# A change to a kernel

A Trainium2 kernel in raw Bass. Each change is traced through the code before it is run; then its result is given, and at the end why.

## The inputs

From the reference program:

~~~python
kernel_name = 'mk_lm_tower_d1_tok_ids512_r4_a87ce0'
~~~

The reference program's inputs, by name, type and shape:

~~~text
x: int32 [16, 128]
L0_tok_emb_2: float32 [25000, 128]
L0_tok_emb_3: float32 [25000, 128]
L0_tok_emb_4: float32 [25000, 128]
L0_tok_proj_w: float32 [128, 384]
L0_tok_proj_b: float32 [128]
L0_attn_Wq: float32 [128, 128]
L0_attn_bq: float32 [128]
L0_attn_Wk: float32 [128, 128]
L0_attn_bk: float32 [128]
L0_attn_Wv: float32 [128, 128]
L0_attn_bv: float32 [128]
L0_attn_Wo: float32 [128, 128]
L0_attn_bo: float32 [128]
L0_ffn_gate_weight: float32 [1, 128, 8]
L0_ffn_experts: float32 [8, 128, 128]
~~~

## The kernel

This version passes the check below. Parts that the changes do not touch are left out, as marked.

~~~python
from contextlib import ExitStack
import concourse.bass as bass
from concourse import mybir
F32 = mybir.dt.float32
BF16 = mybir.dt.bfloat16
F16 = mybir.dt.float16
I32 = mybir.dt.int32
U32 = mybir.dt.uint32
ALU = mybir.AluOpType
ACT = mybir.ActivationFunctionType
AX = mybir.AxisListType
P = 128
T, S, D = 16, 128, 128
H = 8
HD = D // H
NG = 3
VOCAB = 25000
E = 8
CAP = S // E
SUPER = 4
TPS = 4
SPT = P // T
SPS = SPT * TPS
SINKHORN_ITERS = 8
LN_EPS = 1e-5
GATE_EPS = 1e-6
ROUND = float(3 * 2 ** 22)
NO_ROW = float(2 ** 20)
UP = 64.0
WINDOW = 4
W_PROJ = 0
W_V = W_PROJ + NG * D
W_O = W_V + D
W_Q = W_O + D
W_K = W_Q + D
W_GATE = W_K + D
W_BIAS = W_GATE + E
W_ALL = W_BIAS + 4
C_IDENT = 0
C_GROUP = C_IDENT + P
C_COS = C_GROUP + 8
C_SIN = C_COS + T
C_ALL_OF_ROW = C_SIN + T
C_ROW_OF = C_ALL_OF_ROW + P
C_LATER = C_ROW_OF + T
C_SLOT = C_LATER + P
C_ALL = C_SLOT + CAP
class Chain:
    def __init__(self, eng, sem, per=0):
        self.eng, self.sem, self.per, self.n = eng, sem, per, 0
    def begin(self):
        self.n = 0
    def step(self, ins, k=0):
        self.n += 1
        ins.then_inc(self.sem, 1)
        self.eng.wait_ge(self.sem, k * self.per + self.n)
def wait_freed(eng, sem, count):
    if not (isinstance(count, int) and count == 0):
        eng.wait_ge(sem, count)
def lm_layer(nc, x_win, emb_2, emb_3, emb_4, weights, experts, bias_rows, consts, rope, pick, edge, out):
    with ExitStack() as ctx:
        def sb(name, shape, dt=F32):
            return ctx.enter_context(nc.sbuf_tensor(name, shape, dt))
        def sem(name):
            return ctx.enter_context(nc.semaphore(name))
        def halves(name, shape):
            return [sb(name + "_hi", shape, F16), sb(name + "_lo", shape, F16)]
# ... lines 68 to 95 left out
        QT = sb("QT", [P, 2, SPS, T], F16)
        KT = halves("KT", [P, SPS, T])
        V1 = halves("V1", [P, TPS, H, HD + 1])
        Qx = sb("Qx", [P, 2, SPS, H, T], F16)
        smax = sb("smax", [P, SPS])
        prob = sb("prob", [P, SPS, T])
        PT = sb("PT", [P, 2, TPS * H, T], F16)
# ... lines 103 to 107 left out
        x2 = sb("x2", [P, TPS, D])
        x2T = halves("x2T", [P, T, S])
# ... lines 110 to 115 left out
        KA = sb("KA", [P, P])
        KAT = sb("KAT", [P, P])
        R = sb("R", [P, T])
# ... lines 119 to 124 left out
        G = sb("G", [P, P])
# ... lines 126 to 141 left out
        bank = [ctx.enter_context(nc.psum_tensor(f"bank{n}", [P, 512], F32)) for n in range(8)]
        PV, HX, QB, KB, VB, SB, PB = (0, 1), 2, 3, 4, 5, 6, 7
        EMBT = (*PV, QB, KB)
        h2_dram = nc.dram_tensor("h2_scratch", (S * T, D), F32, kind="Internal").ap()
        x2_dram = nc.dram_tensor("x2_scratch", (S * T, D), F32, kind="Internal").ap()
        ident = c_sb[:, C_IDENT:C_IDENT + P]
        group = c_sb[:, C_GROUP:C_GROUP + 8]
# ... lines 149 to 168 left out
        q_hi, k_hi, v_hi, q_lo, k_lo, v_lo = (sem(n) for n in ("q_hi", "k_hi", "v_hi", "q_lo", "k_lo", "v_lo"))
        qx_v, qx_a = sem("qx_v"), sem("qx_a")
        scores_done, shifted, probs_ready = sem("scores_done"), sem("shifted"), sem("probs_ready")
        PT_done, PT_hi, PT_lo, px_v, px_a = (sem(n) for n in ("PT_done", "PT_hi", "PT_lo", "px_v", "px_a"))
        pv_done, attn_ready, attnT_done, attnT_hi, attnT_lo = (
            sem(n) for n in ("pv_done", "attn_ready", "attnT_done", "attnT_hi", "attnT_lo"))
        wo_done, h2_ready, x2_ready, x2_ready_a, x2T_done, x2T_hi, x2T_lo = (
            sem(n) for n in ("wo_done", "h2_ready", "x2_ready", "x2_ready_a", "x2T_done", "x2T_hi", "x2T_lo"))
# ... lines 177 to 183 left out
            sem(n) for n in ("scaled_ready", "rowsumB_done", "top_step", "m_ready", "later_done"))
        slot_ready, wg_ready, slotT_done, onehot_ready = (
            sem(n) for n in ("slot_ready", "wg_ready", "slotT_done", "onehot_ready"))
        xg_done, xg_hi, xg_lo, ohT_done, ohT_copied = (
            sem(n) for n in ("xg_done", "xg_hi", "xg_lo", "ohT_done", "ohT_copied"))
        yT_done, yT_copied, y_done, y_hi, y_lo, scat_done, res_ready = (
            sem(n) for n in ("yT_done", "yT_copied", "y_done", "y_hi", "y_lo", "scat_done", "res_ready"))
        gate_ready, split_done, out_stored = sem("gate_ready"), sem("split_done"), sem("out_stored")
        MASKS_V = 6
        LN_TILES_V = 2
        LN_H, LN_H2, LN_BOTH = slice(0, TPS), slice(TPS, 2 * TPS), slice(0, 2 * TPS)
        CHUNK = 4
        NCH = T // CHUNK
        Y_BANK = (4, 2)
        block = ctx.enter_context(nc.Block())
        @block.sync
        def _(sp):
            sp.dma_start(xi[:, :, :], x_win).then_inc(x_in, 16)
            sp.dma_start(edge_sb[:, :, :], edge).then_inc(x_in, 16)
# ... lines 203 to 209 left out
            with sp.Fori(0, SUPER) as k:
                rows = bass.ds(k * (TPS * P), TPS * P)
                sp.wait_ge(h2_ready, k + 1)
                sp.dma_start(h2_dram[rows, :].rearrange("(i p) d -> p i d", p=P), h2[:, :, :]).then_inc(h2_stored, 16)
                sp.wait_ge(x2_ready, k + 1)
                sp.wait_ge(x2_ready_a, k + 1)
                sp.dma_start(x2_dram[rows, :].rearrange("(i p) d -> p i d", p=P), x2[:, :, :]).then_inc(x2_stored, 16)
            sp.wait_ge(x2_stored, 16 * SUPER)
            sp.dma_start(x2s[:, :, :], x2_dram.rearrange("(s t) d -> s t d", t=T)).then_inc(x2s_in, 16)
            sp.wait_ge(h2_stored, 16 * SUPER)
            sp.dma_start(h2s[:, :, :], h2_dram.rearrange("(s t) d -> s t d", t=T)).then_inc(h2s_in, 16)
            for c in range(NCH):
# ... lines 222 to 226 left out
        def _(pool):
            tables = (emb_2, emb_3, emb_4)
            def gather(k):
# ... lines 230 to 232 left out
                for i, n in order:
# ... lines 234 to 241 left out
                    pool.indirect_dma_start(
                        emb[:, i, n, :], None, tables[n],
                        bass.IndirectOffsetOnAxis(ap=idx_all[:, tile, n:n + 1], axis=0),
                        bounds_check=VOCAB - 1, oob_is_err=False).then_inc(gathered[i], 16)
            def add_bo(k):
                pool.wait_ge(h_ready, k + 1)
                pool.tensor_tensor(hb[:, k * TPS:(k + 1) * TPS, :], h[:, :, :],
                                   brow[:, 2:3, :].to_broadcast([P, TPS, D]), ALU.add).then_inc(hb_done, 1)
# ... lines 250 to 263 left out
        def _(act):
            def guess_rstd(n, cols):
                act.wait_ge(var_ready, n + 1)
                act.activation(log_var[:, cols], var_eps[:, cols], ACT.Ln).then_inc(ln_log, 1)
                act.wait_ge(ln_log, n + 1)
                act.activation(rstd0[:, cols], log_var[:, cols], ACT.Exp, scale=-0.5).then_inc(rstd0_ready, 1)
            def apply(n, cols, src, dst, ready):
                act.wait_ge(shift_ready, n + 1)
                for i in range(LN_TILES_V, TPS):
                    at = cols.start + i
                    ins = act.activation(dst[:, i, :], src[:, i, :], ACT.Identity, bias=shift_by[:, at:at + 1],
                                         scale=rstd[:, at:at + 1])
                ins.then_inc(ready, 1)
            def apply_h2(n, k):
                wait_freed(act, x2_stored, k * 16)
                apply(n, LN_H2, h2, x2, x2_ready_a)
            def embed(k, tiles):
                for i in tiles:
                    act.wait_ge(embT_done, k * TPS + i + 1)
                    if not (isinstance(k, int) and k == 0):
                        act.wait_ge(proj_done, (k - 1) * TPS + i + 1)
                    act.activation(embT[0][:, i, :], bank[EMBT[i]][:, 0:NG * D], ACT.Copy).then_inc(embT_hi, 1)
            def copy_h(k):
                act.wait_ge(proj_done, TPS * (k + 1))
                wait_freed(act, hb_done, k)
                act.activation(h[:, :, :], bank[HX][:, :].rearrange("p (i d) -> p i d", d=D), ACT.Copy,
                               scale=1 / UP).then_inc(h_ready, 1)
            def copy_xnT(k):
                act.wait_ge(xnT_done, k + 1)
                wait_freed(act, v_done, k)
                act.activation(xnT[0][:, :, :], bank[HX][:, :].rearrange("p (s t) -> p s t", t=T),
                               ACT.Copy).then_inc(xnT_hi, 1)
            def take_q(k):
                act.wait_ge(q_done, k + 1)
                wait_freed(act, qx_v, k)
                act.activation(QT[:, 0, :, :].rearrange("p s t -> p t s"), bank[QB][:, :].rearrange("p (t s) -> p t s", t=T),
                               ACT.Copy).then_inc(q_hi, 1)
            def take_k(k):
                act.wait_ge(k_done, k + 1)
                wait_freed(act, scores_done, k)
                act.activation(KT[0][:, :, :].rearrange("p s t -> p t s"), bank[KB][:, :].rearrange("p (t s) -> p t s", t=T),
                               ACT.Copy).then_inc(k_hi, 1)
            def mask_q(k):
                act.wait_ge(q_lo, k + 1)
                for g in range(MASKS_V, H):
                    ins = act.activation(Qx[:, :, :, g, :], QT[:, :, :, :], ACT.Copy, scale=group[:, g:g + 1])
                ins.then_inc(qx_a, 1)
            def take_v(k):
                act.wait_ge(v_done, k + 1)
                wait_freed(act, pv_done, k)
                act.activation(V1[0][:, :, :, 0:HD], bank[VB][:, :].rearrange("p (i g d) -> p i g d", i=TPS, d=HD),
                               ACT.Copy).then_inc(v_hi, 1)
            def exps(k):
                act.wait_ge(shifted, k + 1)
                act.activation(prob[:, :, :], prob[:, :, :], ACT.Exp, scale=1 / UP ** 2).then_inc(probs_ready, 1)
            def take_p(k):
                act.wait_ge(PT_done, k + 1)
                wait_freed(act, px_v, k)
                act.activation(PT[:, 0, :, :], bank[PB][:, :].rearrange("p (a t) -> p a t", t=T), ACT.Copy).then_inc(PT_hi, 1)
            def mask_p(k):
                act.wait_ge(PT_lo, k + 1)
                for g in range(MASKS_V, SPT):
                    ins = act.activation(Px[:, :, :, g, :], PT[:, :, :, :], ACT.Copy, scale=group[:, g:g + 1])
                ins.then_inc(px_a, 1)
            def copy_attnT(k):
                act.wait_ge(attnT_done, k + 1)
                act.activation(attnT[0][:, :, :], bank[SB][:, :].rearrange("p (i d) -> p i d", d=D),
                               ACT.Copy).then_inc(attnT_hi, 1)
            def copy_x2T(k):
                act.wait_ge(x2T_done, k + 1)
                dst = x2T[0][:, :, k * SPS:(k + 1) * SPS] if isinstance(k, int) else x2T[0][:, :, bass.ds(k * SPS, SPS)]
                act.activation(dst.rearrange("p t s -> p s t"), bank[VB][:, :].rearrange("p (s t) -> p s t", t=T),
                               ACT.Copy).then_inc(x2T_hi, 1)
            act.preload_act_table_set("natural_log_exp_and_others")
            act.wait_ge(w_in, 16)
            act.activation(w_h[0][:, :], w_sb[:, 0:W_BIAS], ACT.Copy, scale=UP).then_inc(w_hi, 1)
            act.wait_ge(brow_in, 16)
            act.activation(brow_h[0][:, :, :], brow[:, :, :], ACT.Copy, scale=UP).then_inc(w_hi, 1)
            def take_rope(n, j):
                act.wait_ge(rope_mm, 4 * n + j + 1)
                act.activation((wq_rot, wk_rot)[n][0][:, :, 32 * j:32 * j + 32],
                               bank[4 + j][:, :].rearrange("p (t c) -> p t c", c=32), ACT.Copy,
                               scale=HD ** -0.5 if n == 0 else 1.0).then_inc(rope_hi, 1)
            for j in range(4):
                take_rope(0, j)
            act.wait_ge(brotT_done, 1)
            act.activation(b_rotT[0][0:2 * T, :], bank[VB][0:2 * T, 0:D], ACT.Copy).then_inc(brotT_hi, 1)
            embed(0, range(TPS))
            copy_h(0)
            take_rope(1, 0)
            guess_rstd(0, LN_H)
            take_rope(1, 1)
            apply(0, LN_H, h, xn, xn_ready_a)
            take_rope(1, 2)
            take_rope(1, 3)
            copy_xnT(0)
            take_q(0)
            take_k(0)
            mask_q(0)
            take_v(0)
            embed(1, range(TPS))
            copy_h(1)
            guess_rstd(1, LN_H)
            exps(0)
            apply(1, LN_H, h, xn, xn_ready_a)
            def supertile(k, before, a_next, emb_next):
                if a_next:
                    copy_xnT(k + 1)
                take_p(k)
                if before:
                    copy_x2T(k - 1)
                mask_p(k)
                if a_next:
                    take_q(k + 1)
                    take_k(k + 1)
                    mask_q(k + 1)
                    take_v(k + 1)
                copy_attnT(k)
                if emb_next:
                    embed(k + 2, range(TPS))
                    copy_h(k + 2)
                guess_rstd(k + 2, LN_BOTH if emb_next else LN_H2)
                if emb_next:
                    apply(k + 2, LN_H, h, xn, xn_ready_a)
                if a_next:
                    exps(k + 1)
                apply_h2(k + 2, k)
            supertile(0, False, True, True)
            with act.Fori(1, SUPER - 2) as k:
                supertile(k, True, True, True)
            act.wait_ge(exp_in, 16)
            act.activation(exp_h[0][:, :, :], exp_sb[:, :, :], ACT.Copy, scale=UP).then_inc(exp_hi, 1)
            supertile(SUPER - 2, True, True, False)
            supertile(SUPER - 1, True, False, False)
            copy_x2T(SUPER - 1)
            act.wait_ge(x2s_in, 16)
            act.activation(x2s_h[0][:, :, :], x2s[:, :, :], ACT.Copy).then_inc(x2s_hi, 1)
            for step in range(NCH + 2):
                if step < NCH:
                    c = step
                    act.wait_ge(xg_done, c + 1)
                    if c >= 2:
                        act.wait_ge(yT_done, c - 1)
                    act.activation(xg[0][:, c % 2, :, :, :].rearrange("p e b j -> p b e j"),
                                   bank[0][:, :].rearrange("p (b e j) -> p b e j", b=CHUNK, e=E), ACT.Copy).then_inc(xg_hi, 1)
                    act.wait_ge(ohT_done, c + 1)
                    act.activation(onehotT[:, c * CHUNK:(c + 1) * CHUNK, :],
                                   bank[6 + c % 2][:, 0:256].bitcast(F16).rearrange("p (b s) -> p b s", b=CHUNK),
                                   ACT.Copy).then_inc(ohT_copied, 1)
                if 1 <= step <= NCH:
                    c = step - 1
                    act.wait_ge(yT_done, c + 1)
                    act.activation(yT[:, c % 2, :, :, :].rearrange("p b e j -> p e b j"),
                                   bank[3][:, :].rearrange("p (e b j) -> p e b j", b=CHUNK, e=E), ACT.Copy).then_inc(yT_copied, 1)
                if 2 <= step:
                    c = step - 2
# ... lines 420 to 422 left out
                    act.activation(y[0][:, c % 2, :, :], bank[Y_BANK[c % 2]][:, :].rearrange("p (b d) -> p b d", b=CHUNK),
                                   ACT.Copy).then_inc(y_hi, 1)
        @block.tensor
        def _(pe):
            def product(dst, w, x, start=True, stop=True):
                pe.matmul(dst, w[0], x[0], start=start, stop=False)
                pe.matmul(dst, w[0], x[1], start=False, stop=False)
                return pe.matmul(dst, w[1], x[0], start=False, stop=stop)
            def bias(dst, n):
                for part in range(2):
                    pe.matmul(dst, mean_of[:, :], brow_h[part][:, n:n + 1, :].to_broadcast([P, TPS, D]),
                              start=(part == 0), stop=False)
            def rope(n, j):
                if n == 1:
                    pe.wait_ge(rope_lo, j + 1)
                rows, w0 = slice(32 * j, 32 * j + 32), (W_Q, W_K)[n]
                product(bank[4 + j][:, :], [w_h[part][rows, w0:w0 + D] for part in range(2)],
                        [rope_h[rows, part, :, :] for part in range(2)]).then_inc(rope_mm, 1)
            def turn(k, i):
                pe.wait_ge(gathered[i], (k + 1) * (16 * NG))
                if i < 2:
                    if not isinstance(k, int) or k > 1:
                        pe.wait_ge(attn_ready, k - 1)
                else:
                    wait_freed(pe, (q_lo, k_lo)[i - 2], k)
                for n in range(NG):
                    ins = pe.transpose(bank[EMBT[i]][:, n * D:(n + 1) * D], emb[:, i, n, :], ident)
                ins.then_inc(embT_done, 1)
            def project(k, i):
                if i == 0:
                    wait_freed(pe, xnT_lo, k)
                    bias(bank[HX][:, :], 0)
                pe.wait_ge(embT_hi, k * TPS + i + 1)
                pe.wait_ge(embT_lo, k * TPS + i + 1)
                for n in range(NG):
                    ins = product(bank[HX][:, i * D:(i + 1) * D],
                                  [embT[part][:, i, n * D:(n + 1) * D] for part in range(2)],
                                  [w_h[part][:, W_PROJ + n * D:W_PROJ + (n + 1) * D] for part in range(2)],
                                  start=False, stop=(i == TPS - 1 and n == NG - 1))
                ins.then_inc(proj_done, 1)
            def transpose_xn(k):
                pe.wait_ge(xn_ready, k + 1)
                pe.wait_ge(xn_ready_a, k + 1)
                for i in range(TPS):
                    ins = pe.transpose(bank[HX][:, i * D:(i + 1) * D], xn[:, i, :], ident)
                ins.then_inc(xnT_done, 1)
            def rotated(n, b, w, done):
                for part in range(2):
                    pe.matmul(bank[b][:, :], b_rotT[part][:, :], pick_sb[:, n, :], start=(part == 0), stop=False)
                for t in range(T):
                    ins = product(bank[b][:, t * SPS:(t + 1) * SPS], [w[part][:, t, :] for part in range(2)],
                                  [xnT[part][:, :, t] for part in range(2)], start=False, stop=(t == T - 1))
                ins.then_inc(done, 1)
            def query_key(k):
                pe.wait_ge(xnT_hi, k + 1)
                pe.wait_ge(xnT_lo, k + 1)
                rotated(0, QB, wq_rot, q_done)
                rotated(1, KB, wk_rot, k_done)
            def value(k):
                wait_freed(pe, v_lo, k)
                if not isinstance(k, int) or k > 1:
                    pe.wait_ge(x2T_hi, k - 1)
                    pe.wait_ge(x2T_lo, k - 1)
                bias(bank[VB][:, :], 1)
                for i in range(TPS):
                    ins = product(bank[VB][:, i * D:(i + 1) * D],
                                  [xnT[part][:, i * SPT:(i + 1) * SPT, :].rearrange("p s t -> p (s t)") for part in range(2)],
                                  [w_h[part][:, W_V:W_V + D] for part in range(2)], start=False, stop=(i == TPS - 1))
                ins.then_inc(v_done, 1)
            def scores(k):
                pe.wait_ge(k_lo, k + 1)
                pe.wait_ge(qx_v, k + 1)
                pe.wait_ge(qx_a, k + 1)
                wait_freed(pe, attnT_lo, k)
                for s in range(SPS):
                    ins = product(bank[SB][:, s * T:(s + 1) * T],
                                  [Qx[:, part, s, :, :].rearrange("p g t -> p (g t)") for part in range(2)],
                                  [KT[part][:, s, :] for part in range(2)])
                ins.then_inc(scores_done, 1)
            def transpose_x2(k):
                pe.wait_ge(x2_ready, k + 1)
                pe.wait_ge(x2_ready_a, k + 1)
                if isinstance(k, int) and k == SUPER - 1:
                    pe.wait_ge(x2T_hi, k)
                    pe.wait_ge(x2T_lo, k)
                else:
                    pe.wait_ge(v_lo, k + 2)
                for i in range(TPS):
                    ins = pe.transpose(bank[VB][:, i * D:(i + 1) * D], x2[:, i, :], ident)
                ins.then_inc(x2T_done, 1)
            def transpose_prob(k):
                pe.wait_ge(probs_ready, k + 1)
                wait_freed(pe, h2_ready, k)
                for i in range(TPS):
                    ins = pe.transpose(bank[PB][:, i * P:(i + 1) * P],
                                       prob[:, i * SPT:(i + 1) * SPT, :].rearrange("p s t -> p (s t)"), ident)
                ins.then_inc(PT_done, 1)
            def weigh_v(k):
                pe.wait_ge(px_v, k + 1)
                pe.wait_ge(px_a, k + 1)
                pe.wait_ge(v_lo, k + 1)
                for i in range(TPS):
                    for g in range(H):
                        at = ((i % 2) * H + g) * (HD + 1)
                        ins = product(bank[PV[i // 2]][:, at:at + HD + 1],
                                      [Px[:, part, i * H + g, :, :].rearrange("p s t -> p (s t)") for part in range(2)],
                                      [V1[part][:, i, g, :] for part in range(2)])
                ins.then_inc(pv_done, 1)
            def transpose_attn(k):
                pe.wait_ge(attn_ready, k + 1)
                for i in range(TPS):
                    ins = pe.transpose(bank[SB][:, i * D:(i + 1) * D], attn[:, i, :], ident)
                ins.then_inc(attnT_done, 1)
            def project_out(k):
                pe.wait_ge(attnT_hi, k + 1)
                pe.wait_ge(attnT_lo, k + 1)
                for i in range(TPS):
                    ins = product(bank[PB][:, i * D:(i + 1) * D], [attnT[part][:, i, :] for part in range(2)],
                                  [w_h[part][:, W_O:W_O + D] for part in range(2)])
                ins.then_inc(wo_done, 1)
            pe.wait_ge(w_lo, 1)
            pe.wait_ge(rope_in, 16)
            for j in range(4):
                rope(0, j)
            pe.wait_ge(c_in, 16)
            pe.wait_ge(setup_done, 1)
            pe.wait_ge(rope_lo, 2)
            pe.transpose(bank[VB][0:2 * T, 0:D], b_rot[:, :, :].rearrange("p n t -> p (n t)"), ident).then_inc(brotT_done, 1)
            pe.wait_ge(w_lo, 2)
            for i in range(TPS):
# ... lines 553 to 558 left out
                rope(1, j)
            transpose_xn(0)
            pe.wait_ge(rope_lo, 8)
            pe.wait_ge(pick_in, 16)
            query_key(0)
            value(0)
            for i in range(TPS):
                turn(1, i)
            scores(0)
            for i in range(TPS):
                project(1, i)
            def supertile(k, before, a_next, emb_next):
                if a_next:
                    transpose_xn(k + 1)
                transpose_prob(k)
                if before:
                    transpose_x2(k - 1)
                if a_next:
                    query_key(k + 1)
                weigh_v(k)
                if a_next:
                    value(k + 1)
                transpose_attn(k)
                if emb_next:
                    for i in range(TPS):
                        turn(k + 2, i)
                project_out(k)
                if emb_next:
                    for i in range(TPS):
                        project(k + 2, i)
                if a_next:
                    scores(k + 1)
            supertile(0, False, True, True)
            with pe.Fori(1, SUPER - 2) as k:
                supertile(k, True, True, True)
            supertile(SUPER - 2, True, True, False)
            supertile(SUPER - 1, True, False, False)
            transpose_x2(SUPER - 1)
            pe.wait_ge(x2T_hi, SUPER)
            pe.wait_ge(x2T_lo, SUPER)
            for b in range(T):
                ins = product(bank[0][:, b * E:(b + 1) * E], [x2T[part][:, b, :] for part in range(2)],
                              [w_h[part][:, W_GATE:W_GATE + E] for part in range(2)])
            ins.then_inc(logits_done, 1)
            pe.wait_ge(ka_ready, 1)
            pe.transpose(bank[1][:, 0:P], KA[:, :], ident).then_inc(kaT_done, 1)
            with pe.Fori(0, SINKHORN_ITERS - 1) as n:
                pe.wait_ge(r_ready, n + 1)
                pe.matmul(bank[2][:, 0:T], KA[:, :], R[:, :], start=True, stop=True).then_inc(colsum_done, 1)
                pe.wait_ge(c_ready, n + 1)
                pe.matmul(bank[3][:, 0:T], KAT[:, :], Cj[:, :], start=True, stop=True).then_inc(rowsum_done, 1)
            pe.wait_ge(r_ready, SINKHORN_ITERS)
            pe.matmul(bank[2][:, 0:T], KA[:, :], R[:, :], start=True, stop=True).then_inc(colsum_done, 1)
            pe.wait_ge(scaled_ready, 1)
            pe.matmul(bank[3][:, 0:P], scaled[:, :], KAT[:, :], start=True, stop=True).then_inc(rowsumB_done, 1)
            pe.wait_ge(split_done, 1)
            pe.wait_ge(m_ready, 1)
            pe.matmul(bank[4][:, 0:P], later_bf[:, :], M_bf[:, :], start=True, stop=True).then_inc(later_done, 1)
            pe.wait_ge(slot_ready, 1)
            pe.transpose(bank[5][:, 0:P], slot[:, :], ident).then_inc(slotT_done, 1)
            pe.wait_ge(wg_ready, 1)
            pe.transpose(bank[6][:, 0:P], wgate[:, :], ident).then_inc(slotT_done, 1)
            pe.wait_ge(split_done, 1)
            pe.wait_ge(x2s_hi, 1)
# ... lines 623 to 644 left out
            def apply_experts(c):
                pe.wait_ge(xg_hi, c + 1)
                pe.wait_ge(xg_lo, c + 1)
                if c >= 1:
                    pe.wait_ge(yT_copied, c)
                w = CHUNK * CAP
                for e in range(E):
                    ins = product(bank[3][:, e * w:(e + 1) * w], [exp_h[part][:, e, :] for part in range(2)],
                                  [xg[part][:, c % 2, e, :, :] for part in range(2)])
                ins.then_inc(yT_done, 1)
            def turn_y(c):
                pe.wait_ge(yT_copied, c + 1)
                if c >= 2:
                    pe.wait_ge(y_lo, c - 1)
                for b in range(CHUNK):
                    ins = pe.transpose(bank[Y_BANK[c % 2]][:, b * P:(b + 1) * P],
                                       yT[:, c % 2, b, :, :].rearrange("p e j -> p (e j)"), ident)
                ins.then_inc(y_done, 1)
            def scatter(c):
                pe.wait_ge(y_hi, c + 1)
                pe.wait_ge(y_lo, c + 1)
                pe.wait_ge(ohT_copied, c + 1)
                if c >= 1:
                    pe.wait_ge(res_ready, c)
                for b in range(CHUNK):
                    for part in range(2):
                        ins = pe.matmul(bank[5][:, b * D:(b + 1) * D], onehotT[:, c * CHUNK + b, :],
                                        y[part][:, c % 2, b, :], start=(part == 0), stop=(part == 1))
                ins.then_inc(scat_done, 1)
# ... lines 674 to 683 left out
        def _(dve):
            ids = Chain(dve, ids_step)
            def mod_vocab(v):
                ids.step(dve.tensor_scalar(quot[:, :], v, 1.0 / VOCAB, 0.5 / VOCAB - 0.5, ALU.mult, ALU.add))
                ids.step(dve.tensor_scalar(quot[:, :], quot[:, :], ROUND, -ROUND, ALU.add, ALU.add))
                ids.step(dve.scalar_tensor_tensor(v, quot[:, :], -float(VOCAB), v, ALU.mult, ALU.add))
            def emit(n):
                dve.tensor_tensor(idx_all[:, :, n], gram[:, n, :], edge_sb[:, n, :], ALU.add).then_inc(idx_ready, 1)
            def shift_in(dst, prev, byte):
                ids.step(dve.scalar_tensor_tensor(dst, prev, 64.0, byte, ALU.mult, ALU.add))
            dve.wait_ge(x_in, 32)
# ... lines 695 to 726 left out
            ins.then_inc(setup_done, 1)
            def ln_stats(src, cols):
                for i in range(TPS):
                    ins = dve.bn_stats(stats[:, cols.start + i, :], src[:, i, :])
                return ins
            def ln_variance(n, cols):
                even, odd = stats[:, cols, 1], stats[:, cols, 4]
                dve.wait_ge(ln_step, n * LN_STEPS + 1)
                dve.tensor_tensor(mean[:, cols], even, odd, ALU.add)
                dve.tensor_tensor(mdiff[:, cols], even, odd, ALU.subtract)
                dve.tensor_tensor(var_eps[:, cols], stats[:, cols, 2], stats[:, cols, 5], ALU.add).then_inc(ln_step, 1)
                dve.wait_ge(ln_step, n * LN_STEPS + 2)
                dve.tensor_scalar(mean[:, cols], mean[:, cols], 0.5, None, ALU.mult)
                dve.tensor_scalar(var_eps[:, cols], var_eps[:, cols], 1.0 / D, LN_EPS, ALU.mult, ALU.add)
                dve.scalar_tensor_tensor(mdiff[:, cols], mdiff[:, cols], 0.25, mdiff[:, cols], ALU.mult, ALU.mult)\
                    .then_inc(ln_step, 1)
                dve.wait_ge(ln_step, n * LN_STEPS + 3)
                dve.tensor_tensor(var_eps[:, cols], var_eps[:, cols], mdiff[:, cols], ALU.add).then_inc(var_ready, 1)
            def ln_refine(n, cols):
                dve.wait_ge(rstd0_ready, n + 1)
                dve.scalar_tensor_tensor(nwt[:, cols], rstd0[:, cols], -0.5, rstd0[:, cols], ALU.mult, ALU.mult)\
                    .then_inc(ln_step, 1)
                dve.wait_ge(ln_step, n * LN_STEPS + 4)
                dve.tensor_tensor(nwt[:, cols], nwt[:, cols], var_eps[:, cols], ALU.mult).then_inc(ln_step, 1)
                dve.wait_ge(ln_step, n * LN_STEPS + 5)
                dve.scalar_tensor_tensor(rstd[:, cols], nwt[:, cols], 1.5, rstd0[:, cols], ALU.add, ALU.mult)\
                    .then_inc(ln_step, 1)
                dve.wait_ge(ln_step, n * LN_STEPS + 6)
                dve.scalar_tensor_tensor(shift_by[:, cols], mean[:, cols], -1.0, rstd[:, cols], ALU.mult, ALU.mult)\
                    .then_inc(shift_ready, 1)
            def ln_apply(cols, src, dst, ready):
                for i in range(LN_TILES_V):
                    at = cols.start + i
                    ins = dve.tensor_scalar(dst[:, i, :], src[:, i, :], mean[:, at:at + 1], rstd[:, at:at + 1],
                                            ALU.subtract, ALU.mult)
                ins.then_inc(ready, 1)
            LN_STEPS = 6
            def low(dst, src, hi, hi_ready, count, ready):
                dve.wait_ge(hi_ready, count)
                dve.tensor_tensor(dst, src, hi, ALU.subtract).then_inc(ready, 1)
            def embed(k, tiles):
                for i in tiles:
                    low(embT[1][:, i, :], bank[EMBT[i]][:, 0:NG * D], embT[0][:, i, :], embT_hi,
                        k * TPS + i + 1, embT_lo)
            def stats_h(k):
                dve.wait_ge(h_ready, k + 1)
                ln_stats(h, LN_H).then_inc(ln_step, 1)
            def take_xnT(k):
                low(xnT[1][:, :, :], bank[HX][:, :].rearrange("p (s t) -> p s t", t=T), xnT[0][:, :, :], xnT_hi, k + 1, xnT_lo)
            def take_q(k):
                wait_freed(dve, qx_a, k)
                low(QT[:, 1, :, :].rearrange("p s t -> p t s"), bank[QB][:, :].rearrange("p (t s) -> p t s", t=T),
                    QT[:, 0, :, :].rearrange("p s t -> p t s"), q_hi, k + 1, q_lo)
            def mask_q(k, heads):
                dve.wait_ge(q_lo, k + 1)
                wait_freed(dve, scores_done, k)
                for g in heads:
                    ins = dve.tensor_scalar(Qx[:, :, :, g, :], QT[:, :, :, :], group[:, g:g + 1], None, ALU.mult)
                if MASKS_V - 1 in heads:
                    ins.then_inc(qx_v, 1)
            def take_k(k):
                low(KT[1][:, :, :].rearrange("p s t -> p t s"), bank[KB][:, :].rearrange("p (t s) -> p t s", t=T),
                    KT[0][:, :, :].rearrange("p s t -> p t s"), k_hi, k + 1, k_lo)
            def take_v(k):
                low(V1[1][:, :, :, 0:HD], bank[VB][:, :].rearrange("p (i g d) -> p i g d", i=TPS, d=HD),
                    V1[0][:, :, :, 0:HD], v_hi, k + 1, v_lo)
            def maximum(k):
                dve.wait_ge(scores_done, k + 1)
                dve.tensor_reduce(smax[:, :], bank[SB][:, :].rearrange("p (s t) -> p s t", t=T), AX.X, ALU.max)\
                    .then_inc(max_done, 1)
            def subtract_max(k):
                dve.wait_ge(max_done, k + 1)
                dve.tensor_tensor(prob[:, :, :], bank[SB][:, :].rearrange("p (s t) -> p s t", t=T),
                                  smax[:, :].unsqueeze(2).to_broadcast([P, SPS, T]), ALU.subtract).then_inc(shifted, 1)
            def take_p(k):
                wait_freed(dve, px_a, k)
                low(PT[:, 1, :, :], bank[PB][:, :].rearrange("p (a t) -> p a t", t=T), PT[:, 0, :, :], PT_hi, k + 1, PT_lo)
            def mask_p(k, positions):
                dve.wait_ge(PT_lo, k + 1)
                for g in positions:
                    ins = dve.tensor_scalar(Px[:, :, :, g, :], PT[:, :, :, :], group[:, g:g + 1], None, ALU.mult)
                if MASKS_V - 1 in positions:
                    ins.then_inc(px_v, 1)
            def normalise(k):
                dve.wait_ge(pv_done, k + 1)
                o = [bank[PV[n]][:, 0:2 * H * (HD + 1)].rearrange("p (a d) -> p a d", d=HD + 1) for n in range(2)]
                for n in range(2):
                    ins = dve.reciprocal(rden[:, n, :], o[n][:, :, HD])
                ins.then_inc(rden_done, 1)
                dve.wait_ge(rden_done, k + 1)
                for n in range(2):
                    ins = dve.tensor_tensor(attn[:, 2 * n:2 * n + 2, :].rearrange("p i (g d) -> p (i g) d", d=HD),
                                            o[n][:, :, 0:HD], rden[:, n, :].unsqueeze(2).to_broadcast([P, 2 * H, HD]),
                                            ALU.mult)
                ins.then_inc(attn_ready, 1)
            def take_attnT(k):
                low(attnT[1][:, :, :], bank[SB][:, :].rearrange("p (i d) -> p i d", d=D), attnT[0][:, :, :],
                    attnT_hi, k + 1, attnT_lo)
            def residual(k, emb_next):
                dve.wait_ge(wo_done, k + 1)
                dve.wait_ge(hb_done, k + 1)
                wait_freed(dve, h2_stored, k * 16)
                wait_freed(dve, x2_stored, k * 16)
                src = hb[:, k * TPS:(k + 1) * TPS, :] if isinstance(k, int) else hb[:, bass.ds(k * TPS, TPS), :]
                dve.scalar_tensor_tensor(h2[:, :, :], bank[PB][:, :].rearrange("p (i d) -> p i d", d=D), 1 / UP ** 2, src,
                                         ALU.mult, ALU.add).then_inc(h2_ready, 1)
                dve.wait_ge(h2_ready, k + 1)
                ins = ln_stats(h2, LN_H2)
                if not emb_next:
                    ins.then_inc(ln_step, 1)
            def take_rope(n, j):
                dve.wait_ge(rope_hi, 4 * n + j + 1)
                w = (wq_rot, wk_rot)[n]
                dve.scalar_tensor_tensor(w[1][:, :, 32 * j:32 * j + 32],
                                         bank[4 + j][:, :].rearrange("p (t c) -> p t c", c=32),
                                         HD ** -0.5 if n == 0 else 1.0,
                                         w[0][:, :, 32 * j:32 * j + 32], ALU.mult, ALU.subtract).then_inc(rope_lo, 1)
# ... lines 844 to 849 left out
            stats_h(0)
            ln_variance(0, LN_H)
            take_rope(1, 0)
            ln_refine(0, LN_H)
            ln_apply(LN_H, h, xn, xn_ready)
            for j in range(1, 4):
                take_rope(1, j)
            take_xnT(0)
            take_q(0)
            mask_q(0, range(MASKS_V))
            take_k(0)
            take_v(0)
            embed(1, range(TPS))
            maximum(0)
            subtract_max(0)
            stats_h(1)
            ln_variance(1, LN_H)
            ln_refine(1, LN_H)
            ln_apply(LN_H, h, xn, xn_ready)
            def take_x2T(k):
                cols = slice(k * SPS, (k + 1) * SPS) if isinstance(k, int) else bass.ds(k * SPS, SPS)
                low(x2T[1][:, :, cols].rearrange("p t s -> p s t"), bank[VB][:, :].rearrange("p (s t) -> p s t", t=T),
                    x2T[0][:, :, cols].rearrange("p t s -> p s t"), x2T_hi, k + 1, x2T_lo)
            def supertile(k, before, a_next, emb_next):
                if a_next:
                    take_xnT(k + 1)
                take_p(k)
                mask_p(k, range(MASKS_V))
                if before:
                    take_x2T(k - 1)
                if a_next:
                    take_q(k + 1)
                    mask_q(k + 1, range(MASKS_V))
                normalise(k)
                if a_next:
                    take_k(k + 1)
                take_attnT(k)
                if a_next:
                    take_v(k + 1)
                if emb_next:
                    embed(k + 2, range(TPS))
                residual(k, emb_next)
                if emb_next:
                    stats_h(k + 2)
                cols = LN_BOTH if emb_next else LN_H2
                ln_variance(k + 2, cols)
                if a_next:
                    maximum(k + 1)
                ln_refine(k + 2, cols)
                if emb_next:
                    ln_apply(LN_H, h, xn, xn_ready)
                if a_next:
                    subtract_max(k + 1)
                ln_apply(LN_H2, h2, x2, x2_ready)
            supertile(0, False, True, True)
            with dve.Fori(1, SUPER - 2) as k:
                supertile(k, True, True, True)
            dve.wait_ge(exp_hi, 1)
            dve.scalar_tensor_tensor(exp_h[1][:, :, :].rearrange("p e d -> p (e d)"), exp_sb[:, :, :].rearrange("p e d -> p (e d)"),
                                     UP, exp_h[0][:, :, :].rearrange("p e d -> p (e d)"), ALU.mult,
                                     ALU.subtract).then_inc(exp_lo, 1)
            dve.tensor_copy(later_bf[:, :], c_sb[:, C_LATER:C_LATER + P])
            dve.tensor_copy(ident_h[:, :], ident).then_inc(split_done, 1)
            supertile(SUPER - 2, True, True, False)
            supertile(SUPER - 1, True, False, False)
            take_x2T(SUPER - 1)
            sink = Chain(dve, sink_step, per=1)
            dve.wait_ge(logits_done, 1)
            dve.tensor_scalar(KA[:, :], bank[0][:, 0:P], 1 / UP, GATE_EPS, ALU.mult, ALU.max).then_inc(ka_ready, 1)
            dve.wait_ge(ka_ready, 1)
            dve.memset(R[:, :], 1.0).then_inc(r_ready, 1)
            dve.wait_ge(kaT_done, 1)
            dve.tensor_copy(KAT[:, :], bank[1][:, 0:P]).then_inc(kb_ready, 1)
            with dve.Fori(0, SINKHORN_ITERS - 1) as n:
# ... lines 924 to 951 left out
            def one_hot(c):
                n = CHUNK * E
                dve.tensor_tensor(onehot[:, c * CHUNK:(c + 1) * CHUNK, :, :].rearrange("p b e j -> p (b e) j"),
                                  slotT[:, c * n:(c + 1) * n].unsqueeze(2).to_broadcast([P, n, CAP]),
                                  slot_no.unsqueeze(1).to_broadcast([P, n, CAP]), ALU.is_equal).then_inc(onehot_ready, 1)
# ... lines 957 to 1026 left out
def kernel(x, L0_tok_emb_2, L0_tok_emb_3, L0_tok_emb_4, L0_tok_proj_w, L0_tok_proj_b, L0_attn_Wq, L0_attn_bq,
# ... lines 1028 to 1031 left out
    def swap_halves(b):
        return np.asarray(b).reshape(H, 2, HD // 2)[:, ::-1].reshape(D)
# ... lines 1034 to 1051 left out
    args = [nc.dram_tensor(n, a.shape, mybir.dt.from_np(a.dtype), kind="ExternalInput").ap() for n, a in arrays.items()]
    args.append(nc.dram_tensor("out", (T, S, D), F32, kind="ExternalOutput").ap())
# ... lines 1054 to 1056 left out
~~~

## The check

Each version is built for the chip and then run in the instruction-level simulator with its race detector on. The run must end, and the outputs must be finite and agree with the reference within bounds. A version can fail by a data race, a semaphore race, a deadlock, NaN or inf, wrong values, a read of memory that it has not written, or a refusal by the build. The simulator fills memory that was never written with NaN and refuses most reads of bytes that still belong to an earlier tile. The race detector takes semaphore waits and drains, with what follows from them, as order. Queue order serves between TensorE's matmuls and transposes, except in the row-tile case below; on another engine it does not order a compute instruction's write after an earlier compute instruction's read, whatever the distance. It also counts as data races, when nothing orders them, two engines on one PSUM bank and 32-partition quadrant, reads included; two matmuls from different row tiles of one tiling mode into one bank and quadrant; and two Pool instructions in which different Q7 cores both read or both write the same 16 partitions, the cores being counted from each operand's start partition. A wait on an engine's compute instruction covers its earlier compute instructions. Most reads of SBUF or PSUM bytes last written under another tensor's name are refused, padding included.

## Change 1, to the kernel above

~~~diff
--- before.py
+++ after.py
@@ -190,6 +190,7 @@
             sem(n) for n in ("yT_done", "yT_copied", "y_done", "y_hi", "y_lo", "scat_done", "res_ready"))
         gate_ready, split_done, out_stored = sem("gate_ready"), sem("split_done"), sem("out_stored")
         MASKS_V = 6
+        MASKS_QV = 5
         LN_TILES_V = 2
         LN_H, LN_H2, LN_BOTH = slice(0, TPS), slice(TPS, 2 * TPS), slice(0, 2 * TPS)
         CHUNK = 4
@@ -303,11 +304,10 @@
                 wait_freed(act, scores_done, k)
                 act.activation(KT[0][:, :, :].rearrange("p s t -> p t s"), bank[KB][:, :].rearrange("p (t s) -> p t s", t=T),
                                ACT.Copy).then_inc(k_hi, 1)
-            def mask_q(k):
+            def mask_q(k, heads):
                 act.wait_ge(q_lo, k + 1)
-                for g in range(MASKS_V, H):
-                    ins = act.activation(Qx[:, :, :, g, :], QT[:, :, :, :], ACT.Copy, scale=group[:, g:g + 1])
-                ins.then_inc(qx_a, 1)
+                for g in heads:
+                    act.activation(Qx[:, :, :, g, :], QT[:, :, :, :], ACT.Copy, scale=group[:, g:g + 1]).then_inc(qx_a, 1)
             def take_v(k):
                 act.wait_ge(v_done, k + 1)
                 wait_freed(act, pv_done, k)
@@ -332,7 +332,7 @@
             def copy_x2T(k):
                 act.wait_ge(x2T_done, k + 1)
                 dst = x2T[0][:, :, k * SPS:(k + 1) * SPS] if isinstance(k, int) else x2T[0][:, :, bass.ds(k * SPS, SPS)]
-                act.activation(dst.rearrange("p t s -> p s t"), bank[VB][:, :].rearrange("p (s t) -> p s t", t=T),
+                act.activation(dst.rearrange("p t s -> p s t"), bank[PB][:, :].rearrange("p (s t) -> p s t", t=T),
                                ACT.Copy).then_inc(x2T_hi, 1)
             act.preload_act_table_set("natural_log_exp_and_others")
             act.wait_ge(w_in, 16)
@@ -359,26 +359,27 @@
             copy_xnT(0)
             take_q(0)
             take_k(0)
-            mask_q(0)
+            mask_q(0, range(MASKS_QV, H))
             take_v(0)
             embed(1, range(TPS))
+            exps(0)
             copy_h(1)
             guess_rstd(1, LN_H)
-            exps(0)
+            take_p(0)
+            mask_p(0)
             apply(1, LN_H, h, xn, xn_ready_a)
-            def supertile(k, before, a_next, emb_next):
-                if a_next:
-                    copy_xnT(k + 1)
-                take_p(k)
-                if before:
-                    copy_x2T(k - 1)
-                mask_p(k)
+            copy_xnT(1)
+            def rest(k, before, a_next, emb_next):
                 if a_next:
                     take_q(k + 1)
                     take_k(k + 1)
-                    mask_q(k + 1)
+                    mask_q(k + 1, range(MASKS_QV, H - 1))
                     take_v(k + 1)
+                if before:
+                    copy_x2T(k - 1)
                 copy_attnT(k)
+                if a_next:
+                    mask_q(k + 1, range(H - 1, H))
                 if emb_next:
                     embed(k + 2, range(TPS))
                     copy_h(k + 2)
@@ -387,14 +388,20 @@
                     apply(k + 2, LN_H, h, xn, xn_ready_a)
                 if a_next:
                     exps(k + 1)
+                if emb_next:
+                    copy_xnT(k + 2)
                 apply_h2(k + 2, k)
-            supertile(0, False, True, True)
+            def supertile(k, a_next, emb_next):
+                take_p(k)
+                mask_p(k)
+                rest(k, True, a_next, emb_next)
+            rest(0, False, True, True)
             with act.Fori(1, SUPER - 2) as k:
-                supertile(k, True, True, True)
+                supertile(k, True, True)
             act.wait_ge(exp_in, 16)
             act.activation(exp_h[0][:, :, :], exp_sb[:, :, :], ACT.Copy, scale=UP).then_inc(exp_hi, 1)
-            supertile(SUPER - 2, True, True, False)
-            supertile(SUPER - 1, True, False, False)
+            supertile(SUPER - 2, True, False)
+            supertile(SUPER - 1, False, False)
             copy_x2T(SUPER - 1)
             act.wait_ge(x2s_in, 16)
             act.activation(x2s_h[0][:, :, :], x2s[:, :, :], ACT.Copy).then_inc(x2s_hi, 1)
@@ -480,9 +487,6 @@
                 rotated(1, KB, wk_rot, k_done)
             def value(k):
                 wait_freed(pe, v_lo, k)
-                if not isinstance(k, int) or k > 1:
-                    pe.wait_ge(x2T_hi, k - 1)
-                    pe.wait_ge(x2T_lo, k - 1)
                 bias(bank[VB][:, :], 1)
                 for i in range(TPS):
                     ins = product(bank[VB][:, i * D:(i + 1) * D],
@@ -492,7 +496,7 @@
             def scores(k):
                 pe.wait_ge(k_lo, k + 1)
                 pe.wait_ge(qx_v, k + 1)
-                pe.wait_ge(qx_a, k + 1)
+                pe.wait_ge(qx_a, (k + 1) * (H - MASKS_QV))
                 wait_freed(pe, attnT_lo, k)
                 for s in range(SPS):
                     ins = product(bank[SB][:, s * T:(s + 1) * T],
@@ -503,12 +507,11 @@
                 pe.wait_ge(x2_ready, k + 1)
                 pe.wait_ge(x2_ready_a, k + 1)
                 if isinstance(k, int) and k == SUPER - 1:
-                    pe.wait_ge(x2T_hi, k)
-                    pe.wait_ge(x2T_lo, k)
+                    pe.wait_ge(h2_ready, k + 1)
                 else:
-                    pe.wait_ge(v_lo, k + 2)
+                    pe.wait_ge(PT_lo, k + 2)
                 for i in range(TPS):
-                    ins = pe.transpose(bank[VB][:, i * D:(i + 1) * D], x2[:, i, :], ident)
+                    ins = pe.transpose(bank[PB][:, i * D:(i + 1) * D], x2[:, i, :], ident)
                 ins.then_inc(x2T_done, 1)
             def transpose_prob(k):
                 pe.wait_ge(probs_ready, k + 1)
@@ -536,6 +539,7 @@
             def project_out(k):
                 pe.wait_ge(attnT_hi, k + 1)
                 pe.wait_ge(attnT_lo, k + 1)
+                wait_freed(pe, x2T_lo, k)
                 for i in range(TPS):
                     ins = product(bank[PB][:, i * D:(i + 1) * D], [attnT[part][:, i, :] for part in range(2)],
                                   [w_h[part][:, W_O:W_O + D] for part in range(2)])
@@ -565,17 +569,17 @@
             for i in range(TPS):
                 turn(1, i)
             scores(0)
-            for i in range(TPS):
-                project(1, i)
-            def supertile(k, before, a_next, emb_next):
-                if a_next:
-                    transpose_xn(k + 1)
+            project(1, 0)
+            project(1, 1)
+            transpose_prob(0)
+            project(1, 2)
+            project(1, 3)
+            def supertile(k, a_next, emb_next):
                 transpose_prob(k)
-                if before:
-                    transpose_x2(k - 1)
                 if a_next:
                     query_key(k + 1)
                 weigh_v(k)
+                transpose_x2(k - 1)
                 if a_next:
                     value(k + 1)
                 transpose_attn(k)
@@ -588,11 +592,24 @@
                         project(k + 2, i)
                 if a_next:
                     scores(k + 1)
-            supertile(0, False, True, True)
+                if emb_next:
+                    transpose_xn(k + 2)
+            weigh_v(0)
+            transpose_xn(1)
+            query_key(1)
+            value(1)
+            transpose_attn(0)
+            for i in range(TPS):
+                turn(2, i)
+            project_out(0)
+            for i in range(TPS):
+                project(2, i)
+            scores(1)
+            transpose_xn(2)
             with pe.Fori(1, SUPER - 2) as k:
-                supertile(k, True, True, True)
-            supertile(SUPER - 2, True, True, False)
-            supertile(SUPER - 1, True, False, False)
+                supertile(k, True, True)
+            supertile(SUPER - 2, True, False)
+            supertile(SUPER - 1, False, False)
             transpose_x2(SUPER - 1)
             pe.wait_ge(x2T_hi, SUPER)
             pe.wait_ge(x2T_lo, SUPER)
@@ -774,7 +791,7 @@
             def take_xnT(k):
                 low(xnT[1][:, :, :], bank[HX][:, :].rearrange("p (s t) -> p s t", t=T), xnT[0][:, :, :], xnT_hi, k + 1, xnT_lo)
             def take_q(k):
-                wait_freed(dve, qx_a, k)
+                wait_freed(dve, qx_a, k * (H - MASKS_QV))
                 low(QT[:, 1, :, :].rearrange("p s t -> p t s"), bank[QB][:, :].rearrange("p (t s) -> p t s", t=T),
                     QT[:, 0, :, :].rearrange("p s t -> p t s"), q_hi, k + 1, q_lo)
             def mask_q(k, heads):
@@ -782,7 +799,7 @@
                 wait_freed(dve, scores_done, k)
                 for g in heads:
                     ins = dve.tensor_scalar(Qx[:, :, :, g, :], QT[:, :, :, :], group[:, g:g + 1], None, ALU.mult)
-                if MASKS_V - 1 in heads:
+                if MASKS_QV - 1 in heads:
                     ins.then_inc(qx_v, 1)
             def take_k(k):
                 low(KT[1][:, :, :].rearrange("p s t -> p t s"), bank[KB][:, :].rearrange("p (t s) -> p t s", t=T),
@@ -856,36 +873,32 @@
                 take_rope(1, j)
             take_xnT(0)
             take_q(0)
-            mask_q(0, range(MASKS_V))
+            mask_q(0, range(MASKS_QV))
             take_k(0)
             take_v(0)
             embed(1, range(TPS))
             maximum(0)
             subtract_max(0)
+            take_p(0)
             stats_h(1)
             ln_variance(1, LN_H)
+            mask_p(0, range(MASKS_V))
             ln_refine(1, LN_H)
             ln_apply(LN_H, h, xn, xn_ready)
             def take_x2T(k):
                 cols = slice(k * SPS, (k + 1) * SPS) if isinstance(k, int) else bass.ds(k * SPS, SPS)
-                low(x2T[1][:, :, cols].rearrange("p t s -> p s t"), bank[VB][:, :].rearrange("p (s t) -> p s t", t=T),
+                low(x2T[1][:, :, cols].rearrange("p t s -> p s t"), bank[PB][:, :].rearrange("p (s t) -> p s t", t=T),
                     x2T[0][:, :, cols].rearrange("p t s -> p s t"), x2T_hi, k + 1, x2T_lo)
-            def supertile(k, before, a_next, emb_next):
-                if a_next:
-                    take_xnT(k + 1)
-                take_p(k)
-                mask_p(k, range(MASKS_V))
-                if before:
-                    take_x2T(k - 1)
+            def rest(k, before, a_next, emb_next):
                 if a_next:
                     take_q(k + 1)
-                    mask_q(k + 1, range(MASKS_V))
+                    mask_q(k + 1, range(MASKS_QV))
                 normalise(k)
                 if a_next:
                     take_k(k + 1)
+                if before:
+                    take_x2T(k - 1)
                 take_attnT(k)
-                if a_next:
-                    take_v(k + 1)
                 if emb_next:
                     embed(k + 2, range(TPS))
                 residual(k, emb_next)
@@ -901,17 +914,25 @@
                 if a_next:
                     subtract_max(k + 1)
                 ln_apply(LN_H2, h2, x2, x2_ready)
-            supertile(0, False, True, True)
+            def supertile(k, a_next, emb_next):
+                take_v(k)
+                if a_next:
+                    take_xnT(k + 1)
+                take_p(k)
+                mask_p(k, range(MASKS_V))
+                rest(k, True, a_next, emb_next)
+            take_xnT(1)
+            rest(0, False, True, True)
             with dve.Fori(1, SUPER - 2) as k:
-                supertile(k, True, True, True)
+                supertile(k, True, True)
             dve.wait_ge(exp_hi, 1)
             dve.scalar_tensor_tensor(exp_h[1][:, :, :].rearrange("p e d -> p (e d)"), exp_sb[:, :, :].rearrange("p e d -> p (e d)"),
                                      UP, exp_h[0][:, :, :].rearrange("p e d -> p (e d)"), ALU.mult,
                                      ALU.subtract).then_inc(exp_lo, 1)
             dve.tensor_copy(later_bf[:, :], c_sb[:, C_LATER:C_LATER + P])
             dve.tensor_copy(ident_h[:, :], ident).then_inc(split_done, 1)
-            supertile(SUPER - 2, True, True, False)
-            supertile(SUPER - 1, True, False, False)
+            supertile(SUPER - 2, True, False)
+            supertile(SUPER - 1, False, False)
             take_x2T(SUPER - 1)
             sink = Chain(dve, sink_step, per=1)
             dve.wait_ge(logits_done, 1)
~~~

### Trace

1. Hunks in order.
 - `MASKS_QV = 5` is a new constant.
 - ACT `mask_q(k, heads)` now increments `qx_a` once per head.
 - `copy_x2T` reads bank PB (7) instead of VB (5).
 - ACT prelude: `exps(0)` moves up, and `take_p(0)`, `mask_p(0)` and `copy_xnT(1)` are added. The supertile is split into `rest`, with `mask_q` split in two and `copy_x2T` later.
 - ACT loop and tail calls: `copy_xnT(k + 2)` at the end of `rest`, and new signatures.
 - PE `value` loses its two x2T waits.
 - `scores` waits `qx_a` at `(k + 1) * (H - MASKS_QV)`.
 - `transpose_x2` writes PB and waits `PT_lo`, or `h2_ready` for the last one.
 - `project_out` gains `wait_freed(pe, x2T_lo, k)`.
 - PE prelude and supertile are reordered: `transpose_prob(0)` sits between projections, `transpose_xn` moves to the end, `transpose_x2` moves after `weigh_v`.
 - DVE `take_q` and `mask_q` get the new counts.
 - DVE prelude: `take_p(0)` is put before `stats_h(1)`, and `mask_p(0)` after `ln_variance(1)`. `take_x2T` reads PB.
 - DVE supertile: `take_v` moves to its head, `take_xnT` follows, the rest goes into `rest`.

2. `qx_a` counts. For k=0, `mask_q(0, range(MASKS_QV, H))` does heads 5, 6, 7 and gives 3. For later k, heads 5, 6 and then 7 give 2+1=3. `scores(k)` waits 3(k+1) and `take_q(k)` on DVE waits 3k: 3, 6, 9, 12 against 0, 3, 6, 9. DVE does heads 0..4, and `MASKS_QV - 1 in heads` is true, so `qx_v` rises once. All eight heads are written.

3. QT on ACT: could `take_q(k+1)` overwrite QT while an ACT mask of k still reads? `take_q(k+1)` waits `q_done` k+2. PE issues `query_key(k+1)` after `scores(k)`, which waited `qx_a` 3(k+1). The semaphore path covers head 7 too, so this place is ordered.

4. Bank 7 now has three writers. In `supertile(1)`, `transpose_prob(1)` waits `h2_ready` 1, so `residual(0)` has read. `transpose_x2(0)` waits `PT_lo` 2, so DVE `take_p(1)` is done, and through `PT_hi` ACT's as well. `project_out(1)` waits `x2T_lo` 1, so both x2T readers are done. The last `transpose_x2(3)` waits `h2_ready` 4. No pair is left open.

5. Bank 5 after the removed waits: the removed `x2T_hi`/`x2T_lo` guarded VB against x2T readers, which no longer use VB. `wait_freed(pe, v_lo, k)` still covers `take_v(k-1)`. `weigh_v(k)` waits `v_lo` k+1, given by `take_v(k)` at the head of the DVE supertile.

6. x2 reuse with `transpose_x2(k-1)` issued later: `residual(k)` waits `wo_done` k+1. That is issued on PE after `transpose_x2(k-1)`, and TensorE instructions complete in order. The DVE and ACT writes of x2 for k both follow `residual(k)`, ACT's through `shift_ready`, so the reads finish first.

7. Prelude order must now be run, since `take_p(0)` was added on two engines. PE: `turn(1, 0..3)`, `scores(0)`, `project(1, 0)`, `project(1, 1)`, `transpose_prob(0)`, `project(1, 2)`, `project(1, 3)`, `weigh_v(0)`.
 - `scores(0)` needs `k_lo` 1, `qx_v` 1, `qx_a` 3. DVE and ACT have provided these before their `embed(1)`.
 - DVE then runs `maximum(0)` and `subtract_max(0)`, making `shifted` 1.
 - ACT runs `exps(0)`, making `probs_ready` 1. PE passes `transpose_prob(0)`, and `PT_done` is 1.
 - `project(1, 3)` brings `proj_done` to 8, so ACT can pass that wait in `copy_h(1)`. The Pool's `hb_done` 1 comes from `add_bo(0)`, whose call site is left out.

8. Question: do ACT and DVE agree on the order of `take_p(0)` and the LN of tile group 1?
 - ACT order: `copy_h(1)`, `guess_rstd(1, LN_H)`, `take_p(0)`, `mask_p(0)`.
 - DVE order: `subtract_max(0)`, `take_p(0)`, `stats_h(1)`, `ln_variance(1, LN_H)`, `mask_p(0, ...)`.

 ACT in `guess_rstd(1, ...)` executes `act.wait_ge(var_ready, n + 1)`, that is `var_ready` >= 2. The printed increments are the `.then_inc(var_ready, 1)` of `ln_variance`: `ln_variance(0)` gave 1, and the second comes from `ln_variance(1)`.

 DVE meets `take_p(0)` before that. `wait_freed(dve, px_a, 0)` is skipped. `low(..., PT_hi, k + 1, PT_lo)` then executes `dve.wait_ge(hi_ready, count)`, that is `PT_hi` >= 1. The one printed increment is in ACT's `take_p`: `.then_inc(PT_hi, 1)`, which ACT issues after `guess_rstd(1)`.

9. So ACT holds at `var_ready` >= 2 with the value at 1, and cannot reach `take_p(0)`. DVE holds at `PT_hi` >= 1 with the value at 0, and cannot reach `ln_variance(1)`. Could a queue run past the wait? The Trainium skill's PSUM page states that the ScalarE and VectorE queues are strict FIFO, so nothing behind either wait can supply the increment.

10. Could the old order have hidden this? The old ACT prelude did `guess_rstd(1)`, `exps(0)`, `apply(1)`, and its first `take_p(0)` came in the supertile. The old DVE prelude ran `ln_variance(1)` with no `take_p` before it, so there was no cycle. The new DVE placement of `take_p(0)` creates one.

11. Everything else stalls behind it. PE goes on to `weigh_v(0)` and waits `px_v` 1, which needs DVE's `mask_p(0)`. Sync waits for `h2_ready` 1.

12. Weighing: steps 2 to 6 found the count, bank and reuse changes consistent. The cycle of steps 8 and 9 needs no particular timing: it is met in the prelude before the first supertile ends, on every schedule. No new operand looks illegal: PB is read by ACT and DVE just as VB was, and the fp32 transposes into bank 7 have the same shape. The forecast is a deadlock between ACT at `guess_rstd(1)` and DVE at `take_p(0)`.

Verdict before the run: it deadlocks (chance of passing: 2 in 100).

### Result

The version deadlocked.

~~~text
DeadlockException: Deadlock detected!
simulate(): machine quiescent with 24 timeline(s) still parked — deadlock:
  core 0 I-225: parked on SemWait { wait: SyncWait { sync_type: semaphore, id: 125, ant_name: Some("embT_done"), wait_mode: sem_ge_imm, wait_value: Some(9), wait_reg: None }, receive_overhead_ns: 8 }
  core 0 I-2742: parked on SemWait { wait: SyncWait { sync_type: semaphore, id: 158, ant_name: Some("PT_hi"), wait_mode: sem_ge_imm, wait_value: Some(1), wait_reg: None }, receive_overhead_ns: 7 }
  core 0 I-3179: parked on SemWait { wait: SyncWait { sync_type: semaphore, id: 168, ant_name: Some("h2_ready"), wait_mode: sem_ge_reg, wait_value: None, wait_reg: Some("SP_tmp_66") }, receive_overhead_ns: 0 }
[cut]
~~~

## Trying a fix

Steps 8 and 9 found it: the parked wait `PT_hi` at 1 is DVE's in `take_p(0)`. The `h2_ready` wait is downstream; `embT_done` at 9 likely is too. The message is cut before ACT. Moving ACT's `take_p(0)` ahead of `guess_rstd(1, LN_H)` supplies `PT_hi` and keeps DVE's order.

~~~diff
--- before.py
+++ after.py
@@ -364,7 +364,7 @@
             embed(1, range(TPS))
             exps(0)
+            take_p(0)
             copy_h(1)
             guess_rstd(1, LN_H)
-            take_p(0)
             mask_p(0)
             apply(1, LN_H, h, xn, xn_ready_a)
~~~

After `exps(0)`, PE needs only `project(1, 0)` and `project(1, 1)`, whose embeddings are ready, to reach `transpose_prob(0)`. ACT then raises `PT_hi`, DVE passes to `ln_variance(1, LN_H)`, and ACT's later wait on `var_ready` ends. Bank 7 stays ordered through `PT_done` and `PT_hi`, and no count changes. The risk is a second fault in the reordered supertiles or in the left-out Pool order, but the printed waits show no further cycle. Chance of passing: 91 in 100.

The patched version passed the check.

The run confirms that the cycle is gone and that no second fault follows it; the patched version was not run on a chip. The patch cures the fault. It gives up issuing ACT's `copy_h(1)` and `guess_rstd(1, LN_H)` before its wait on `PT_done`. DVE's `take_p(0)` could instead go between `ln_variance(1, LN_H)` and `mask_p(0, range(MASKS_V))` (not run). That the `embT_done` wait is downstream was inferred; its owner is not named in the message and probably stands in left-out Pool lines.

## Why change 1 failed

The deciding rule comes from the code: each engine's stream holds at its wait, and each missing increment lay behind the other engine's wait. Before the change, the first `take_p(0)` on both engines stood in the supertile, after the prelude's LN exchange. The Trainium skill's strict FIFO for ScalarE and VectorE agrees, so a chip would hang too (not run).

The trace in hindsight. The forecast of a deadlock was right, by the right cause, which steps 8 and 9 decided. Step 1 misplaces two things: `copy_xnT(k + 2)` stands before `apply_h2(k + 2, k)`, not at the end of ACT's `rest`, and DVE's `take_p` and `mask_p` stay in `supertile` instead of going into `rest`. Neither touches the forecast. Step 4 has a false sentence. It says "Bank 7 now has three writers"; `rope` also writes `bank[4 + j]`, which is bank 7 at j = 3, and ACT later copies `onehotT` out of `bank[6 + c % 2]` after `ohT_done`, so a left-out step likely fills bank 7 at odd c too. The `rope` one is closed by `pe.wait_ge(rope_lo, 8)` before `query_key(0)`, ahead of `transpose_prob(0)`. The counts of steps 2, 7 and 8 recount correctly. Step 7 rested on the left-out `add_bo(0)` call. The patched version keeps the `qx_a` counts and bank 7 sharing of steps 2 to 6 and passes, so the check objects to none of them.

To carry over. When one stage is hoisted into the prelude on two engines, compare its place on both against every other semaphore exchange between them: here `PT_hi` from ACT and `var_ready` from DVE had to come in an order both streams could reach.
